# A change to a kernel

A Trainium2 kernel in Tile for eight cores. Each change is traced through the code before it is run; then its result is given, and at the end why.

## The inputs

From the reference program:

~~~python
kernel_name = 'mk_sandwich_d1_jaxref_r8_35064e'
~~~

The reference program's inputs, by name, type and shape, before any split over the cores:

~~~text
L0_attn_x: bfloat16 [8, 512, 128]
L0_attn_Wq: bfloat16 [128, 128]
L0_attn_bq: bfloat16 [128]
L0_attn_Wk: bfloat16 [128, 8]
L0_attn_bk: bfloat16 [8]
L0_attn_Wv: bfloat16 [128, 8]
L0_attn_bv: bfloat16 [8]
L0_attn_Wo: bfloat16 [128, 128]
L0_attn_bo: bfloat16 [128]
L0_ffn_Wqkv: bfloat16 [6, 128, 3072]
L0_ffn_q_scale: bfloat16 [6, 64]
L0_ffn_k_scale: bfloat16 [6, 64]
L0_ffn_Wo: bfloat16 [6, 1024, 128]
L0_ffn_ln_g: bfloat16 [6, 128]
L0_ffn_ln_b: bfloat16 [6, 128]
L0_ffn_W1: bfloat16 [6, 128, 682]
L0_ffn_b1: bfloat16 [6, 682]
L0_ffn_W2: bfloat16 [6, 341, 128]
L0_ffn_b2: bfloat16 [6, 128]
~~~

## The kernel

This version passes the check below.

~~~python
import ml_dtypes
import numpy as np
import concourse.bass as bass
import concourse.tile as tile
from concourse import mybir
BF = mybir.dt.bfloat16
F32 = mybir.dt.float32
ACT = mybir.ActivationFunctionType
ALU = mybir.AluOpType
AX = mybir.AxisListType
NOSYNC = mybir.DependencyInfo(mybir.DependencyClass.NoSync, mybir.DependencyReason.DATA)
S = 512
D = 128
NB = 4
DEPTH = 6
HID = 341
LN2_15 = float(15.0 * np.log(2.0))
def input_shard_spec():
    return {"L0_attn_x": (("core_a", "core_b", "hbm"), None, None)}
def _tables():
    half = np.arange(0, 64, 2, dtype=np.float64)
    inv = 1.0 / 10000.0 ** (half / 64)
    t = np.arange(S, dtype=np.float64)
    ang = inv[:, None] * t[None, :]
    base = (half + 0.4 * 64) / (1.4 * 64)
    scale = base[:, None] ** ((t[None, :] - S // 2) / 16.0)
    c, s = np.cos(ang), np.sin(ang)
    rep = lambda a: np.concatenate([a] * 4, 0)
    sg = lambda a: np.concatenate([-a, a, -a, a], 0)
    return np.stack([rep(c * scale), sg(s * scale), rep(c / scale), sg(s / scale)], 1).astype(ml_dtypes.bfloat16)
def _consts():
    k = np.arange(128)[:, None]
    q = np.arange(128)[None, :]
    ident = np.eye(128)
    band = np.where((q >= k) & (q <= k + 32), 0.0, -1e30)
    caus = np.where(q >= k, 0.0, -1e30)
    prev = np.full((128, 128), -1e30)
    r = np.arange(32)
    prev[96:128, 0:32] = np.where(r[None, :] <= r[:, None], 0.0, -1e30)
    cm = np.eye(128) - 1.0 / 128
    on = np.full((128, 128), 1.0 / 128)
    sel = np.zeros((128, 16, 32))
    for c in range(16):
        sel[0:64, c, c] = 1
        sel[64:128, c, 16 + c] = 1
    rm = np.zeros((128, 4))
    for p in range(128):
        rm[p, (p // 8) % 4] = 1
    b = np.concatenate([ident, band, caus, prev, cm, on, sel.reshape(128, 512)], 1)
    return b.astype(ml_dtypes.bfloat16), np.concatenate([np.eye(128), rm], 1).astype(np.float32)
class K:
    def __init__(self, tc, ins, outs):
        self.tc, self.nc, self.ins, self.outs = tc, tc.nc, ins, outs
    def load(self):
        nc, tc, I = self.nc, self.tc, self.ins
        cp = self.cp
        cb_np, cf_np = _consts()
        self.x_tok = cp.tile([128, NB, D], BF, name="x_tok")
        nc.sync.dma_start(self.x_tok[:], I["L0_attn_x"][0].rearrange("(b p) d -> p b d", p=128))
        cb = cp.tile([128, 6 * 128 + 512], BF, name="cb")
        nc.scalar.dma_start(cb[:], nc.inline_tensor(cb_np, name="cbd")[:])
        cf = cp.tile([128, 132], F32, name="cf")
        nc.scalar.dma_start(cf[:], nc.inline_tensor(cf_np, name="cfd")[:])
        v = lambda i: cb[:, 128 * i : 128 * (i + 1)]
        self.ident, self.band, self.caus, self.prevm, self.cm, self.on128 = [v(i) for i in range(6)]
        self.sel = cb[:, 768:1280].rearrange("p (c r) -> p c r", r=32)
        self.identf = cf[:, 0:128]
        self.rm = cf[:, 128:132]
        self.wq0 = cp.tile([128, 128], BF, name="wq0")
        nc.sync.dma_start(self.wq0[:], I["L0_attn_Wq"][:])
        self.wk0 = cp.tile([128, 16, 8], BF, name="wk0")
        self.wkv = cp.tile([128, 16], BF, name="wkv")
        nc.sync.dma_start(self.wkv[:, 0:8], I["L0_attn_Wk"][:])
        nc.sync.dma_start(self.wkv[:, 8:16], I["L0_attn_Wv"][:])
        self.wo0 = cp.tile([128, 128], BF, name="wo0")
        nc.sync.dma_start(self.wo0[:], I["L0_attn_Wo"][:])
        rows = cp.tile([1, 128 + 128 + 8 + 8], BF, name="rows0")
        nc.scalar.dma_start(rows[:, 0:128], I["L0_attn_bq"][:][None, :])
        nc.scalar.dma_start(rows[:, 128:256], I["L0_attn_bo"][:][None, :])
        nc.scalar.dma_start(rows[:, 256:264], I["L0_attn_bk"][:][None, :])
        nc.scalar.dma_start(rows[:, 264:272], I["L0_attn_bv"][:][None, :])
        self.bq0, self.bo0, self.bk0, self.bv0 = rows[:, 0:128], rows[:, 128:256], rows[:, 256:264], rows[:, 264:272]
        self.ones_row = cp.tile([1, 512], BF, name="ones_row")
        nc.vector.memset(self.ones_row[:], 1.0)
        self.eps = cp.tile([128, 2], F32, name="eps")
        nc.vector.memset(self.eps[:, 0:1], 1e-5)
        nc.vector.memset(self.eps[:, 1:2], LN2_15)
        self.tab0 = cp.tile([128, 4, S], BF, name="tab0")
        nc.scalar.dma_start(self.tab0[:], nc.inline_tensor(_tables(), name="tabd")[:])
        qs = cp.tile([128, 4, DEPTH], BF, name="qs")
        for j, nm in ((0, "L0_ffn_q_scale"), (2, "L0_ffn_k_scale")):
            a = I[nm].rearrange("l d -> d l")
            for hh in (0, 64):
                nc.gpsimd.dma_start(qs[hh : hh + 64, j, :], a[:])
                nc.gpsimd.dma_start(qs[hh : hh + 32, j + 1, :], a[32:64])
                nc.gpsimd.dma_start(qs[hh + 32 : hh + 64, j + 1, :], a[0:32])
        self.qs = cp.tile([128, 4, DEPTH], F32, name="qsf")
        nc.vector.tensor_copy(self.qs[:], qs[:])
        gb = cp.tile([128, 3, DEPTH], BF, name="gb")
        for j, nm in enumerate(("L0_ffn_ln_g", "L0_ffn_ln_b", "L0_ffn_b2")):
            nc.gpsimd.dma_start(gb[:, j, :], I[nm].rearrange("l d -> d l"))
        self.gb = gb
        self.gbf = cp.tile([128, 3, DEPTH], F32, name="gbf")
        nc.vector.tensor_copy(self.gbf[:], gb[:])
        self.wqkv, self.wo, self.w1, self.w2, self.b1 = {}, {}, {}, {}, {}
        for l in range(DEPTH):
            self.load_layer(l)
        self.wk_rep = cp.tile([128, 16, 8], BF, name="wk_rep")
        nc.vector.tensor_copy(self.wk_rep[:], self.wkv[:, None, 0:8].to_broadcast([128, 16, 8]))
        self.bk_rep = cp.tile([1, 16, 8], BF, name="bk_rep")
        nc.vector.tensor_copy(self.bk_rep[:], self.bk0[:, None, :].to_broadcast([1, 16, 8]))
        self.vaug = []
        for i in range(6):
            t = cp.tile([128, 16, 65], BF, name=f"vaug{i}")
            nc.gpsimd.memset(t[:, :, 64:65], 1.0)
            self.vaug.append(t)
        self.v0 = cp.tile([128, NB, 9], BF, name="v0")
        nc.gpsimd.memset(self.v0[:, :, 8:9], 1.0)
    def load_layer(self, l):
        if l >= DEPTH:
            return
        nc, I, wl = self.nc, self.ins, self.wl
        w = wl.tile([128, 3072], BF, name="wqkv")
        nc.sync.dma_start(w[:], I["L0_ffn_Wqkv"][l])
        wo = wl.tile([128, 8, 128], BF, name="wo")
        nc.sync.dma_start(wo[:], I["L0_ffn_Wo"][l].rearrange("(c p) d -> p c d", p=128))
        w1 = wl.tile([128, 2, 384], BF, name="w1")
        nc.gpsimd.memset(w1[:, :, HID:384], 0.0)
        nc.sync.dma_start(w1[:, :, 0:HID], I["L0_ffn_W1"][l].rearrange("p (g h) -> p g h", g=2))
        w2 = wl.tile([128, 3, 128], BF, name="w2")
        nc.gpsimd.memset(w2[64:128, 2, :], 0.0)
        nc.sync.dma_start(w2[:, 0:2, :], I["L0_ffn_W2"][l, 0:256].rearrange("(c p) d -> p c d", p=128))
        nc.sync.dma_start(w2[0 : HID - 256, 2, :], I["L0_ffn_W2"][l, 256:HID])
        b1 = wl.tile([1, 2, 384], BF, name="b1")
        nc.gpsimd.memset(b1[:], 0.0)
        nc.sync.dma_start(b1[:, :, 0:HID], I["L0_ffn_b1"][l].rearrange("(o g h) -> o g h", o=1, g=2))
        self.wqkv[l], self.wo[l], self.w1[l], self.w2[l], self.b1[l] = w, wo, w1, w2, b1
    def layer_prep(self, l):
        nc = self.nc
        tab = self.tp.tile([128, 4, S], BF, name="tab")
        for j in range(4):
            nc.gpsimd.tensor_scalar(tab[:, j, :], self.tab0[:, j, :], self.qs[:, j, l : l + 1], None, ALU.mult)
        w1 = self.w1[l]
        pt = [self.small.tile([1, 512], F32, name="sm") for _ in range(2)]
        b1g = self.tp.tile([1, 2, 384], BF, name="b1g")
        for g in range(2):
            nc.tensor.matmul(pt[g][:, 0:384], self.gb[:, 1, l : l + 1], w1[:, g, :], start=True, stop=True)
            nc.vector.tensor_tensor(b1g[:, g, :], pt[g][:, 0:384], self.b1[l][:, g, :], ALU.add)
        w1g = self.tp.tile([128, 2, 384], BF, name="w1g")
        nc.vector.tensor_scalar(w1g[:], w1[:], self.gbf[:, 0, l : l + 1], None, ALU.mult)
        return tab, b1g, w1g
    def qp(self):
        return self.qpool.tile([128, 8, 128], F32, name="qp")
    def bigp(self, name="big"):
        return self.big.tile([128, 8, 128], F32, name="big")
    def sm(self, shape, dt):
        return self.small.tile(shape, dt, name="sm")
    def ln_tok(self, src, name):
        nc = self.nc
        st = self.wp.tile([128, 6], F32, name="st")
        mv = self.wp.tile([128, 2], F32, name="mv")
        rs = self.wp.tile([128, 2], F32, name="rs")
        nc.vector.bn_stats(st[:], src)
        nc.vector.bn_aggr(mv[:], st[:])
        self.exp_act(rs[:, 0:1], mv[:, 1:2], ACT.Ln, bias=self.eps[:, 0:1])
        self.exp_act(rs[:, 1:2], rs[:, 0:1], ACT.Exp, scale=-0.5)
        return mv, rs
    def attn0(self):
        nc = self.nc
        big = lambda: self.bigp()
        xnT = self.ap.tile([128, S], BF, name="xnT")
        tp = self.sm([128, NB, 128], BF)
        for b in range(NB):
            mv, rs = self.ln_tok(self.x_tok[:, b, :], "a")
            xn = self.wp.tile([128, 128], BF, name="xn")
            nc.vector.tensor_scalar(xn[:], self.x_tok[:, b, :], mv[:, 0:1], rs[:, 1:2], ALU.subtract, ALU.mult)
            nc.tensor.transpose(tp[:, b, :], xn[:], self.ident)
        nc.vector.tensor_copy(xnT[:], tp[:].rearrange("p b t -> p (b t)"))
        qp = self.sm([128, S], F32)
        nc.tensor.matmul(qp[:], self.wq0[:], xnT[:], start=True, stop=False)
        nc.tensor.matmul(qp[:], self.bq0, self.ones_row[:], start=False, stop=True)
        qT = self.ap.tile([128, S], BF, name="qT")
        nc.scalar.copy(qT[:], qp[:])
        kp = self.sm([128, S], F32)
        nc.tensor.matmul(kp[:], self.wk_rep[:].rearrange("p a b -> p (a b)"), xnT[:], start=True, stop=False)
        nc.tensor.matmul(kp[:], self.bk_rep[:].rearrange("p a b -> p (a b)"), self.ones_row[:], start=False, stop=True)
        kz = self.ap.tile([128, 4, S], BF, name="kz")
        for v in range(4):
            nc.vector.tensor_scalar(kz[:, v, :], kp[:], self.rm[:, v : v + 1], None, ALU.mult)
        vp = self.sm([128, NB, 8], F32)
        for b in range(NB):
            nc.tensor.matmul(vp[:, b, :], xnT[:, b * 128 : (b + 1) * 128], self.wkv[:, 8:16], start=True, stop=False)
            nc.tensor.matmul(vp[:, b, :], self.ones_row[:, 0:128], self.bv0, start=False, stop=True)
        nc.vector.tensor_copy(self.v0[:, :, 0:8], vp[:])
        sc = 1.0 / float(np.sqrt(8.0).astype(np.float32))
        P = [self.ap.tile([128, 16, S - 128 * kb], BF, name=f"P0{kb}") for kb in range(NB)]
        for kb in range(NB):
            n = S - 128 * kb
            hpt = {0: 2, 1: 2, 2: 4, 3: 8}[kb]
            hpb = hpt // 2
            for h0 in range(0, 16, hpt):
                ps = big()
                flat = ps[:].rearrange("p a b -> p (a b)")
                for j in range(hpt):
                    h = h0 + j
                    g, v = h // 4, h % 4
                    bank, w = j // hpb, j % hpb
                    o = flat[:, bank * 512 + w * n : bank * 512 + (w + 1) * n]
                    nc.tensor.matmul(o, kz[32 * g : 32 * g + 32, v, kb * 128 : kb * 128 + 128], qT[32 * g : 32 * g + 32, kb * 128 : S],
                                     start=(w == 0), stop=False, skip_group_check=True)
                for j in range(hpt):
                    bank, w = j // hpb, j % hpb
                    o = flat[:, bank * 512 + w * n : bank * 512 + w * n + 128]
                    nc.tensor.matmul(o, self.ident, self.caus, start=False, stop=True, skip_group_check=True)
                src = ps[:].rearrange("p (a c) b -> p a (c b)", a=2)[:, :, 0 : hpb * n]
                dst = P[kb][:, h0 : h0 + hpt, :].rearrange("p (a c) n -> p a (c n)", a=2)
                self.exp_act(dst, src, ACT.Exp, scale=sc)
        x1 = self.x1
        xlT = self.sm([128, NB, 128], BF)
        for qb in range(NB):
            o = self.sm([128, 16, 9], F32)
            for h in range(16):
                for kb in range(qb + 1):
                    nc.tensor.matmul(o[:, h, :], P[kb][:, h, (qb - kb) * 128 : (qb - kb + 1) * 128], self.v0[:, kb, :],
                                     start=(h == 0 and kb == 0), stop=(kb == qb), skip_group_check=True)
            rd = self.den0[:, qb, :]
            nc.vector.reciprocal(rd, o[:, :, 8])
            on = self.wp.tile([128, 16, 8], BF, name="on0")
            nc.vector.tensor_tensor(on[:], o[:, :, 0:8], rd[:, :, None].to_broadcast([128, 16, 8]), ALU.mult)
            ot = self.sm([128, 128], BF)
            nc.tensor.transpose(ot[:], on[:].rearrange("p a b -> p (a b)"), self.ident)
            oT = self.wp.tile([128, 128], BF, name="oT0")
            nc.vector.tensor_copy(oT[:], ot[:])
            ap = self.sm([128, 128], F32)
            nc.tensor.matmul(ap[:], oT[:], self.wo0[:], start=True, stop=False)
            nc.tensor.matmul(ap[:], self.ones_row[:, 0:128], self.bo0, start=False, stop=True)
            mv, rs = self.ln_tok(ap[:], "b")
            ln = self.wp.tile([128, 128], F32, name="ln0")
            nc.vector.tensor_scalar(ln[:], ap[:], mv[:, 0:1], rs[:, 1:2], ALU.subtract, ALU.mult)
            nc.vector.tensor_tensor(x1[:, qb, :], ln[:], self.x_tok[:, qb, :], ALU.add)
            mv, rs = self.ln_tok(x1[:, qb, :], "c")
            xl = self.wp.tile([128, 128], F32, name="xl")
            nc.vector.tensor_scalar(xl[:], x1[:, qb, :], mv[:, 0:1], rs[:, 1:2], ALU.subtract, ALU.mult)
            zt = self.sm([128, 128], F32)
            nc.tensor.transpose(zt[:], xl[:], self.identf)
            nc.vector.tensor_copy(self.z[:, qb * 128 : (qb + 1) * 128], zt[:])
            self.shift(self.xs[0], qb)
    def new_xs(self):
        t = self.xp.tile([128, S + 4], BF, name="xs")
        self.nc.gpsimd.memset(t[64:128, 0:1], 0.0)
        return t
    def shift(self, xs, b, n=1):
        nc = self.nc
        lo, hi = b * 128, (b + n) * 128
        nc.gpsimd.tensor_copy(xs[0:64, lo:hi], self.z[0:64, lo:hi])
        nc.gpsimd.tensor_copy(xs[64:128, lo + 1 : hi + 1], self.z[64:128, lo:hi])
    def resid(self, ps, xs, lo, n, bias=None):
        nc = self.nc
        z = self.z
        def add(out, i0, i1, bs):
            if bias is None:
                nc.vector.tensor_tensor(out, i0, i1, ALU.add)
            else:
                nc.vector.scalar_tensor_tensor(out, i0, bs, i1, ALU.add, ALU.add)
        if xs is not None:
            for r, o in ((slice(64, 128), 1), (slice(0, 64), 0)):
                add(xs[r, lo + o : lo + o + n], ps[r, :], z[r, lo : lo + n], None if bias is None else bias[r])
        add(z[:, lo : lo + n], ps, z[:, lo : lo + n], bias)
    def exp_act(self, *a, **k):
        i = self.nc.scalar.activation(*a, **k)
        self.tc.add_manual_dep(i.ins, self.exp_table.ins.name, NOSYNC, reason="act table")
        self.exps.append(i)
        return i
    def gelu_act(self, *a, **k):
        i = self.nc.scalar.activation(*a, **k)
        for e in self.phase_exps:
            self.tc.add_manual_dep(i.ins, e.ins.name, NOSYNC, reason="act table")
        self.gelus.append(i)
        return i
    def load_exp_table(self):
        t = self.nc.scalar.preload_act_table_set("natural_log_exp_and_others")
        for g in self.gelus:
            self.tc.add_manual_dep(t.ins, g.ins.name, NOSYNC, reason="act table")
        self.gelus = []
        self.exps = []
        self.exp_table = t
    def qkv(self, l, hf, xs, tab):
        nc = self.nc
        lo = hf * 256
        xb = xs[:, lo : lo + 256]
        w = self.wqkv[l]
        raw = self.rawp.tile([128, 2, 8, 256], BF, name="raw")
        sw = self.rp.tile([128, 2, 8, 256], BF, name="sw")
        sq = self.sqp.tile([128, 2, 8, 256], BF, name="sq")
        for j in range(2):
            for u in range(2):
                ps = self.qp()
                pv = ps[:].rearrange("p (c a) t -> p c (a t)", a=2)
                for c in range(4):
                    k = j * 8 + 4 * u + c
                    nc.tensor.matmul(pv[:, c, :], w[:, k * 128 : (k + 1) * 128], xb, start=True, stop=True)
                rg = raw[:, j, 4 * u : 4 * u + 4, :]
                nc.scalar.copy(rg, pv)
                nc.gpsimd.tensor_tensor(sq[:, j, 4 * u : 4 * u + 4], rg, rg, ALU.mult)
            for g in range(4):
                nc.sync.dma_start(sw[32 * g : 32 * g + 32, j], raw[32 * (g ^ 1) : 32 * (g ^ 1) + 32, j])
        for b in (2 * hf, 2 * hf + 1):
            va = self.vaug[(l * 4 + b) % 6]
            vp = self.qp()
            for u in range(2):
                nc.tensor.matmul(vp[:, 4 * u : 4 * u + 4, :], xs[:, b * 128 : b * 128 + 128], w[:, 2048 + 512 * u : 2560 + 512 * u], start=True, stop=True)
            nc.scalar.copy(va[:, :, 0:64], vp[:].rearrange("p a (e d) -> p (a e) d", d=64))
        ssq = self.qp()[0:32, 0:2, :].rearrange("p a t -> p (a t)")
        for j in range(2):
            for c in range(8):
                nc.tensor.matmul(ssq, self.sel[:, j * 8 + c, :], sq[:, j, c, :], start=(j == 0 and c == 0), stop=(j == 1 and c == 7))
        lr = self.wp.tile([32, 2, 256], F32, name="lr")
        rb = self.wp.tile([32, 256], BF, name="rb")
        nc.vector.tensor_scalar(lr[:, 0], ssq, 1e-24, None, ALU.max)
        self.exp_act(lr[:, 1], lr[:, 0], ACT.Ln, scale=float(2.0**30))
        self.exp_act(rb[:], lr[:, 1], ACT.Exp, scale=-0.5, bias=self.eps[0:32, 1:2])
        rd = self.dp.tile([32, 256], BF, name="rd")
        nc.sync.dma_start(rd[:], rb[:])
        rbc = self.rp.tile([128, 2, 8, 256], BF, name="rbc")
        for hh in range(2):
            src = rd[16 * hh : 16 * hh + 16, :].rearrange("c t -> (c t)")[None, :].to_broadcast([64, 4096])
            nc.sync.dma_start(rbc[64 * hh : 64 * hh + 64].rearrange("p j c t -> p (j c t)"), src)
        for j in range(2):
            tb = lambda i: tab[:, 2 * j + i, None, lo : lo + 256].to_broadcast([128, 8, 256])
            nc.vector.tensor_tensor(raw[:, j], raw[:, j], tb(0), ALU.mult)
            nc.vector.tensor_tensor(sw[:, j], sw[:, j], tb(1), ALU.mult)
            nc.vector.tensor_tensor(raw[:, j], raw[:, j], sw[:, j], ALU.add)
            nc.vector.tensor_tensor(raw[:, j], raw[:, j], rbc[:, j], ALU.mult)
        if hf == 0:
            kp = self.kpp.tile([128, 8, 32], BF, name="kp")
            nc.gpsimd.tensor_copy(kp[:], raw[:, 1, :, 224:256])
            self.kprev[l] = kp
        return raw
    def attn(self, l, b, raw, xs_out):
        nc = self.nc
        lo = b * 128
        va = self.vaug[(l * 4 + b) % 6]
        q = raw[:, 0, :, (b % 2) * 128 : (b % 2) * 128 + 128]
        k = raw[:, 1, :, (b % 2) * 128 : (b % 2) * 128 + 128]
        if b == 2:
            kprev = self.kprev[l][:]
        elif b > 0:
            kprev = raw[:, 1, :, 96:128]
        vprev = self.vaug[(l * 4 + b - 1) % 6]
        P = self.pp.tile([128, 2, 2, 4, 128], BF, name="P")
        for u in range(2):
            ps = self.bigp()
            for hh in range(2):
                nc.tensor.matmul(ps[:, 4 * hh : 4 * hh + 4, :], self.ident, self.band[:, None, :].to_broadcast([128, 4, 128]),
                                 start=True, stop=False, skip_group_check=True)
            for cc in range(4):
                for hh in range(2):
                    r = slice(64 * hh, 64 * hh + 64)
                    nc.tensor.matmul(ps[:, 4 * hh + cc, :], k[r, 4 * u + cc, :], q[r, 4 * u + cc, :],
                                     start=False, stop=True, skip_group_check=True)
            self.exp_act(P[:, u].rearrange("p a c t -> p (a c) t"), ps[:], ACT.Exp, scale=8.0)
        if b > 0:
            pps = self.bigp()
            PP = self.pp.tile([128, 2, 8, 32], BF, name="PP")
            pv = pps[:].rearrange("p (a c) t -> p a (c t)", a=2)[96:128, :, 0:256].rearrange("p a (c t) -> p a c t", c=8)
            for hh in range(2):
                nc.tensor.matmul(pv[:, hh], self.ident[96:128, 96:128], self.prevm[96:128, None, 0:32].to_broadcast([32, 8, 32]),
                                 start=True, stop=False, skip_group_check=True, tile_position=(96, 96))
            for c in range(8):
                for hh in range(2):
                    r = slice(64 * hh, 64 * hh + 64)
                    nc.tensor.matmul(pv[:, hh, c, :], kprev[r, c, :], q[r, c, 0:32], start=False, stop=True,
                                     skip_group_check=True, tile_position=(64 * hh, 96))
            self.exp_act(PP[96:128], pv, ACT.Exp, scale=8.0)
        on = self.op.tile([128, 8, 2, 64], BF, name="on")
        for u in range(2):
            o = self.bigp()
            for hh in range(2):
                for cc in range(4):
                    s = 4 * hh + cc
                    h = 8 * u + 2 * cc + hh
                    nc.tensor.matmul(o[:, s, 0:65], P[:, u, hh, cc, :], va[:, h, :], start=(cc == 0), stop=(b == 0), skip_group_check=True)
            if b > 0:
                for hh in range(2):
                    for cc in range(4):
                        s = 4 * hh + cc
                        h = 8 * u + 2 * cc + hh
                        nc.tensor.matmul(o[0:32, s, 0:65], PP[96:128, hh, 4 * u + cc, :], vprev[96:128, h, :],
                                         start=False, stop=True, skip_group_check=True, tile_position=(96, 0))
            rd2 = self.den[:, l, b, u, :]
            nc.vector.reciprocal(rd2, o[:, :, 64])
            nc.vector.tensor_tensor(on[:, 4 * u : 4 * u + 4].rearrange("p c a d -> p a c d"),
                                    o[:, :, 0:64].rearrange("p (a c) d -> p a c d", a=2),
                                    rd2.rearrange("p (a c) -> p a c", a=2)[:, :, :, None].to_broadcast([128, 2, 4, 64]), ALU.mult)
        ot = self.sm([128, 8, 128], BF)
        for c in range(8):
            nc.tensor.transpose(ot[:, c, :], on[:, c].rearrange("p a d -> p (a d)"), self.ident)
        oT = self.op.tile([128, 8, 128], BF, name="oT")
        nc.vector.tensor_copy(oT[:], ot[:])
        wp = self.sm([128, 128], F32)
        for c in range(8):
            nc.tensor.matmul(wp[:], self.wo[l][:, c, :], oT[:, c, :], start=(c == 0), stop=(c == 7))
        self.resid(wp[:], xs_out, lo, 128)
    def ffn_ln(self, l, hf, xs):
        nc = self.nc
        lo = hf * 256
        xb = xs[:, lo : lo + 256]
        d = self.sm([128, 2, 256], F32)
        nc.tensor.matmul(d[:, 0], self.cm, xb, start=True, stop=True)
        ds = self.wp.tile([128, 256], BF, name="ds")
        dd = self.wp.tile([128, 256], F32, name="dd")
        nc.vector.tensor_copy(dd[:], d[:, 0])
        nc.scalar.activation(ds[:], d[:, 0], ACT.Square)
        nc.tensor.matmul(d[:, 1], self.on128, ds[:], start=True, stop=True)
        r = self.wp.tile([128, 2, 256], F32, name="lnr")
        self.exp_act(r[:, 0], d[:, 1], ACT.Ln, bias=self.eps[:, 0:1])
        self.exp_act(r[:, 1], r[:, 0], ACT.Exp, scale=-0.5)
        xn = self.fp.tile([128, 256], BF, name="xnf")
        nc.vector.tensor_tensor(xn[:], dd[:], r[:, 1], ALU.mult)
        return xn
    def ffn(self, l, hf, xn, xs_out, b1g, w1g):
        nc = self.nc
        lo = hf * 256
        pg = {}
        for g in (1, 0):
            pg[g] = self.bigp()[:].rearrange("p (c a) t -> p c (a t)", a=2)
            for c in range(3):
                o = pg[g][:, c, :]
                nc.tensor.matmul(o, b1g[:, g, 128 * c : 128 * c + 128], self.ones_row[:, 0:256], start=True, stop=False)
                nc.tensor.matmul(o, w1g[:, g, 128 * c : 128 * c + 128], xn[:], start=False, stop=True)
        ge = self.fp.tile([128, 3, 256], BF, name="ge")
        self.gelu_act(ge[:], pg[1][:, 0:3, :], ACT.Gelu)
        hm = self.fp.tile([128, 3, 256], BF, name="hm")
        nc.vector.tensor_tensor(hm[:], pg[0][:, 0:3, :], ge[:], ALU.mult)
        o = self.sm([128, 256], F32)
        for c in range(3):
            nc.tensor.matmul(o[:], self.w2[l][:, c, :], hm[:, c, :], start=(c == 0), stop=(c == 2))
        self.resid(o[:], xs_out, lo, 256, self.gbf[:, 2, l : l + 1])
    def final(self, b):
        nc = self.nc
        t = self.sm([128, 128], F32)
        nc.tensor.transpose(t[:], self.z[:, b * 128 : b * 128 + 128], self.identf)
        mv, rs = self.ln_tok(t[:], "f")
        ln = self.wp.tile([128, 128], F32, name="lnf")
        nc.vector.tensor_scalar(ln[:], t[:], mv[:, 0:1], rs[:, 1:2], ALU.subtract, ALU.mult)
        nc.vector.tensor_tensor(self.y[:, b, :], ln[:], self.x1[:, b, :], ALU.add)
    def compute(self):
        prep, raws, xs_ffn, xs_attn = {}, {}, {}, self.xs
        def start(l, hf):
            if l >= DEPTH:
                return
            if hf == 0:
                prep[l] = self.layer_prep(l)
                xs_ffn[l] = self.new_xs()
                if l + 1 < DEPTH:
                    xs_attn[l + 1] = self.new_xs()
            raws[l, hf] = self.qkv(l, hf, xs_attn[l], prep[l][0])
        start(0, 0)
        for l in range(DEPTH):
            for hf in range(2):
                for b in (2 * hf, 2 * hf + 1):
                    self.attn(l, b, raws[l, hf], xs_ffn[l])
                xn = self.ffn_ln(l, hf, xs_ffn[l])
                if hf == 0:
                    start(l, 1)
                else:
                    start(l + 1, 0)
                self.phase_exps = self.exps
                self.ffn(l, hf, xn, xs_attn.get(l + 1), prep[l][1], prep[l][2])
                self.load_exp_table()
        for b in range(NB):
            self.final(b)
def kernel(tc, ins, outs):
    nc = tc.nc
    k = K(tc, ins, outs)
    out = outs[0]
    import contextlib
    with contextlib.ExitStack() as es:
        P = lambda name, bufs, **kw: es.enter_context(tc.tile_pool(name=name, bufs=bufs, **kw))
        k.cp = P("consts", 1)
        k.big = P("big", 2, space=bass.MemoryType.PSUM)
        k.qpool = P("qp", 1, space=bass.MemoryType.PSUM)
        k.small = P("small", 2, space=bass.MemoryType.PSUM)
        k.dp = P("dr", 4, space=bass.MemoryType.DRAM)
        k.wl = P("wl", DEPTH)
        k.tp = P("tp", 2)
        k.xp = P("xp", 6)
        k.wp = P("wp", 2)
        k.kpp = P("kpp", 3)
        k.fp = P("fp", 2)
        k.load()
        k.z = k.cp.tile([128, S], F32, name="z")
        k.x1 = k.cp.tile([128, NB, 128], F32, name="x1")
        k.y = k.cp.tile([128, NB, 128], BF, name="y")
        k.den0 = k.cp.tile([128, NB, 16], F32, name="den0")
        k.den = k.cp.tile([128, DEPTH, NB, 2, 8], F32, name="den")
        k.gelus, k.exps, k.phase_exps, k.kprev = [], [], [], {}
        k.load_exp_table()
        k.xs = {0: k.new_xs()}
        with tc.tile_pool(name="ap", bufs=1) as k.ap:
            k.attn0()
        W = lambda name, bufs: tc.tile_pool(name=name, bufs=bufs)
        with W("rp", 1) as k.rp, W("pp", 2) as k.pp, W("rawp", 2) as k.rawp, W("sqp", 1) as k.sqp, W("op", 2) as k.op:
            k.compute()
        ep = P("ep", 1)
        every = ep.tile([128, 8, NB * 128], BF, name="every")
        with tc.collective(replica_groups=[list(range(8))], shared_outs=[every[:]], sems=1) as cc:
            (recv,) = cc.sems
            cc.remote_dma_broadcast_einops(every[:], k.y[:].rearrange("p b d -> p (b d)"), remote_sem=recv, repeat="R p f -> S p R f")
            cc.wait_inc(recv, 16, acquire=[every[:]])
        for r in range(8):
            nc.sync.dma_start(out=out[r].rearrange("(b p) d -> p b d", p=128), in_=every[:, r, :].rearrange("p (b d) -> p b d", b=NB))
~~~

## The check

Each version is built for the chip and then run in the instruction-level simulator with its race detector on. The run must end, and the outputs must be finite and agree with the reference within bounds. A version can fail by a data race, a semaphore race, a deadlock, NaN or inf, wrong values, a read of memory that it has not written, or a refusal by the build. The simulator fills memory that was never written with NaN and refuses most reads of bytes that still belong to an earlier tile. Tile gives a tile its slot at its first write; tiles of one tag take their slots in the order in which the code first writes them, while other ready work may be reordered; a deadlock over slots is found when the kernel is built. The race detector takes semaphore waits and drains, with what follows from them, as order. Queue order serves between TensorE's matmuls and transposes, except in the row-tile case below; on another engine it does not order a compute instruction's write after an earlier compute instruction's read, whatever the distance. It also counts as data races, when nothing orders them, two engines on one PSUM bank and 32-partition quadrant, reads included; two matmuls from different row tiles of one tiling mode into one bank and quadrant; and two Pool instructions in which different Q7 cores both read or both write the same 16 partitions, the cores being counted from each operand's start partition. A wait on an engine's compute instruction covers its earlier compute instructions. Most reads of SBUF or PSUM bytes last written under another tensor's name are refused, padding included.

## Change 1, to the kernel above

~~~diff
--- before.py
+++ after.py
@@ -141,16 +141,19 @@
         for j in range(4):
             nc.gpsimd.tensor_scalar(tab[:, j, :], self.tab0[:, j, :], self.qs[:, j, l : l + 1], None, ALU.mult)
         w1 = self.w1[l]
-        pt = [self.small.tile([1, 512], F32, name="sm") for _ in range(2)]
-        b1g = self.tp.tile([1, 2, 384], BF, name="b1g")
+        pt = self.sm([128, 2, 3], F32)
         for g in range(2):
-            nc.tensor.matmul(pt[g][:, 0:384], self.gb[:, 1, l : l + 1], w1[:, g, :], start=True, stop=True)
-            nc.vector.tensor_tensor(b1g[:, g, :], pt[g][:, 0:384], self.b1[l][:, g, :], ALU.add)
+            for c in range(3):
+                hs = slice(128 * c, 128 * c + 128)
+                nc.tensor.matmul(pt[:, g, c : c + 1], w1[:, g, hs], self.gb[:, 1, l : l + 1], start=(g == 0 and c == 0), stop=False, skip_group_check=True)
+                nc.tensor.matmul(pt[:, g, c : c + 1], self.b1[l][:, g, hs], self.ones_row[:, 0:1], start=False, stop=True, skip_group_check=True)
+        b1g = self.tp.tile([128, 2, 3], F32, name="b1g")
+        nc.vector.tensor_copy(b1g[:], pt[:])
         w1g = self.tp.tile([128, 2, 384], BF, name="w1g")
         nc.vector.tensor_scalar(w1g[:], w1[:], self.gbf[:, 0, l : l + 1], None, ALU.mult)
         return tab, b1g, w1g
     def qp(self):
-        return self.qpool.tile([128, 8, 128], F32, name="qp")
+        return self.qpool.tile([128, 2, 256], F32, name="qp")
     def bigp(self, name="big"):
         return self.big.tile([128, 8, 128], F32, name="big")
     def sm(self, shape, dt):
@@ -293,24 +296,17 @@
         sw = self.rp.tile([128, 2, 8, 256], BF, name="sw")
         sq = self.sqp.tile([128, 2, 8, 256], BF, name="sq")
         for j in range(2):
-            for u in range(2):
+            for u in range(4):
                 ps = self.qp()
-                pv = ps[:].rearrange("p (c a) t -> p c (a t)", a=2)
-                for c in range(4):
-                    k = j * 8 + 4 * u + c
-                    nc.tensor.matmul(pv[:, c, :], w[:, k * 128 : (k + 1) * 128], xb, start=True, stop=True)
-                rg = raw[:, j, 4 * u : 4 * u + 4, :]
-                nc.scalar.copy(rg, pv)
-                nc.gpsimd.tensor_tensor(sq[:, j, 4 * u : 4 * u + 4], rg, rg, ALU.mult)
+                for c in range(2):
+                    k = j * 8 + 2 * u + c
+                    nc.tensor.matmul(ps[:, c, :], w[:, k * 128 : (k + 1) * 128], xb, start=True, stop=True)
+                rg = raw[:, j, 2 * u : 2 * u + 2, :]
+                nc.scalar.copy(rg, ps[:])
+                nc.gpsimd.tensor_tensor(sq[:, j, 2 * u : 2 * u + 2], rg, rg, ALU.mult)
             for g in range(4):
                 nc.sync.dma_start(sw[32 * g : 32 * g + 32, j], raw[32 * (g ^ 1) : 32 * (g ^ 1) + 32, j])
-        for b in (2 * hf, 2 * hf + 1):
-            va = self.vaug[(l * 4 + b) % 6]
-            vp = self.qp()
-            for u in range(2):
-                nc.tensor.matmul(vp[:, 4 * u : 4 * u + 4, :], xs[:, b * 128 : b * 128 + 128], w[:, 2048 + 512 * u : 2560 + 512 * u], start=True, stop=True)
-            nc.scalar.copy(va[:, :, 0:64], vp[:].rearrange("p a (e d) -> p (a e) d", d=64))
-        ssq = self.qp()[0:32, 0:2, :].rearrange("p a t -> p (a t)")
+        ssq = self.qp()[0:32, 0, :]
         for j in range(2):
             for c in range(8):
                 nc.tensor.matmul(ssq, self.sel[:, j * 8 + c, :], sq[:, j, c, :], start=(j == 0 and c == 0), stop=(j == 1 and c == 7))
@@ -325,28 +321,33 @@
         for hh in range(2):
             src = rd[16 * hh : 16 * hh + 16, :].rearrange("c t -> (c t)")[None, :].to_broadcast([64, 4096])
             nc.sync.dma_start(rbc[64 * hh : 64 * hh + 64].rearrange("p j c t -> p (j c t)"), src)
-        for j in range(2):
-            tb = lambda i: tab[:, 2 * j + i, None, lo : lo + 256].to_broadcast([128, 8, 256])
-            nc.vector.tensor_tensor(raw[:, j], raw[:, j], tb(0), ALU.mult)
-            nc.vector.tensor_tensor(sw[:, j], sw[:, j], tb(1), ALU.mult)
-            nc.vector.tensor_tensor(raw[:, j], raw[:, j], sw[:, j], ALU.add)
-            nc.vector.tensor_tensor(raw[:, j], raw[:, j], rbc[:, j], ALU.mult)
+        for b in (2 * hf, 2 * hf + 1):
+            va = self.vaug[(l * 4 + b) % 6]
+            for u in range(2):
+                vp = self.qp()[:].rearrange("p a t -> p (a t)")
+                nc.tensor.matmul(vp, xs[:, b * 128 : b * 128 + 128], w[:, 2048 + 512 * u : 2560 + 512 * u], start=True, stop=True)
+                nc.scalar.copy(va[:, 8 * u : 8 * u + 8, 0:64], vp.rearrange("p (e d) -> p e d", d=64))
+        halves = [(j, slice(4 * u, 4 * u + 4)) for j in range(2) for u in range(2)]
+        for j, cs in halves:
+            tb = lambda i: tab[:, 2 * j + i, None, lo : lo + 256].to_broadcast([128, 4, 256])
+            nc.vector.tensor_tensor(raw[:, j, cs], raw[:, j, cs], tb(0), ALU.mult)
+            nc.vector.tensor_tensor(sw[:, j, cs], sw[:, j, cs], tb(1), ALU.mult)
+            nc.vector.tensor_tensor(raw[:, j, cs], raw[:, j, cs], sw[:, j, cs], ALU.add)
+        for j, cs in halves:
+            nc.vector.tensor_tensor(raw[:, j, cs], raw[:, j, cs], rbc[:, j, cs], ALU.mult)
         if hf == 0:
             kp = self.kpp.tile([128, 8, 32], BF, name="kp")
             nc.gpsimd.tensor_copy(kp[:], raw[:, 1, :, 224:256])
             self.kprev[l] = kp
         return raw
-    def attn(self, l, b, raw, xs_out):
-        nc = self.nc
-        lo = b * 128
-        va = self.vaug[(l * 4 + b) % 6]
+    def scores(self, l, b, raw):
+        nc = self.nc
         q = raw[:, 0, :, (b % 2) * 128 : (b % 2) * 128 + 128]
         k = raw[:, 1, :, (b % 2) * 128 : (b % 2) * 128 + 128]
         if b == 2:
             kprev = self.kprev[l][:]
         elif b > 0:
             kprev = raw[:, 1, :, 96:128]
-        vprev = self.vaug[(l * 4 + b - 1) % 6]
         P = self.pp.tile([128, 2, 2, 4, 128], BF, name="P")
         for u in range(2):
             ps = self.bigp()
@@ -360,18 +361,25 @@
                                      start=False, stop=True, skip_group_check=True)
             self.exp_act(P[:, u].rearrange("p a c t -> p (a c) t"), ps[:], ACT.Exp, scale=8.0)
         if b > 0:
-            pps = self.bigp()
             PP = self.pp.tile([128, 2, 8, 32], BF, name="PP")
-            pv = pps[:].rearrange("p (a c) t -> p a (c t)", a=2)[96:128, :, 0:256].rearrange("p a (c t) -> p a c t", c=8)
+            pv = self.sm([128, 2, 8, 32], F32)[96:128]
             for hh in range(2):
                 nc.tensor.matmul(pv[:, hh], self.ident[96:128, 96:128], self.prevm[96:128, None, 0:32].to_broadcast([32, 8, 32]),
-                                 start=True, stop=False, skip_group_check=True, tile_position=(96, 96))
+                                 start=(hh == 0), stop=False, skip_group_check=True, tile_position=(96, 96))
             for c in range(8):
                 for hh in range(2):
                     r = slice(64 * hh, 64 * hh + 64)
                     nc.tensor.matmul(pv[:, hh, c, :], kprev[r, c, :], q[r, c, 0:32], start=False, stop=True,
                                      skip_group_check=True, tile_position=(64 * hh, 96))
             self.exp_act(PP[96:128], pv, ACT.Exp, scale=8.0)
+        else:
+            PP = None
+        return P, PP
+    def pv_wo(self, l, b, P, PP, xs_out):
+        nc = self.nc
+        lo = b * 128
+        va = self.vaug[(l * 4 + b) % 6]
+        vprev = self.vaug[(l * 4 + b - 1) % 6]
         on = self.op.tile([128, 8, 2, 64], BF, name="on")
         for u in range(2):
             o = self.bigp()
@@ -396,7 +404,7 @@
         for c in range(8):
             nc.tensor.transpose(ot[:, c, :], on[:, c].rearrange("p a d -> p (a d)"), self.ident)
         oT = self.op.tile([128, 8, 128], BF, name="oT")
-        nc.vector.tensor_copy(oT[:], ot[:])
+        nc.scalar.copy(oT[:], ot[:])
         wp = self.sm([128, 128], F32)
         for c in range(8):
             nc.tensor.matmul(wp[:], self.wo[l][:, c, :], oT[:, c, :], start=(c == 0), stop=(c == 7))
@@ -426,12 +434,13 @@
             pg[g] = self.bigp()[:].rearrange("p (c a) t -> p c (a t)", a=2)
             for c in range(3):
                 o = pg[g][:, c, :]
-                nc.tensor.matmul(o, b1g[:, g, 128 * c : 128 * c + 128], self.ones_row[:, 0:256], start=True, stop=False)
-                nc.tensor.matmul(o, w1g[:, g, 128 * c : 128 * c + 128], xn[:], start=False, stop=True)
+                nc.tensor.matmul(o, w1g[:, g, 128 * c : 128 * c + 128], xn[:], start=True, stop=True)
         ge = self.fp.tile([128, 3, 256], BF, name="ge")
-        self.gelu_act(ge[:], pg[1][:, 0:3, :], ACT.Gelu)
         hm = self.fp.tile([128, 3, 256], BF, name="hm")
-        nc.vector.tensor_tensor(hm[:], pg[0][:, 0:3, :], ge[:], ALU.mult)
+        for c in range(3):
+            self.gelu_act(ge[:, c], pg[1][:, c, :], ACT.Gelu, bias=b1g[:, 1, c : c + 1])
+        for c in range(3):
+            nc.vector.scalar_tensor_tensor(hm[:, c], pg[0][:, c, :], b1g[:, 0, c : c + 1], ge[:, c], ALU.add, ALU.mult)
         o = self.sm([128, 256], F32)
         for c in range(3):
             nc.tensor.matmul(o[:], self.w2[l][:, c, :], hm[:, c, :], start=(c == 0), stop=(c == 2))
@@ -446,20 +455,25 @@
         nc.vector.tensor_tensor(self.y[:, b, :], ln[:], self.x1[:, b, :], ALU.add)
     def compute(self):
         prep, raws, xs_ffn, xs_attn = {}, {}, {}, self.xs
-        def start(l, hf):
-            if l >= DEPTH:
-                return
-            if hf == 0:
+        def prepare(l):
+            if l < DEPTH:
                 prep[l] = self.layer_prep(l)
                 xs_ffn[l] = self.new_xs()
                 if l + 1 < DEPTH:
                     xs_attn[l + 1] = self.new_xs()
-            raws[l, hf] = self.qkv(l, hf, xs_attn[l], prep[l][0])
+        def start(l, hf):
+            if l < DEPTH:
+                raws[l, hf] = self.qkv(l, hf, xs_attn[l], prep[l][0])
+        prepare(0)
         start(0, 0)
         for l in range(DEPTH):
             for hf in range(2):
-                for b in (2 * hf, 2 * hf + 1):
-                    self.attn(l, b, raws[l, hf], xs_ffn[l])
+                b0, b1 = 2 * hf, 2 * hf + 1
+                raw = raws[l, hf]
+                p0 = self.scores(l, b0, raw)
+                p1 = self.scores(l, b1, raw)
+                self.pv_wo(l, b0, *p0, xs_ffn[l])
+                self.pv_wo(l, b1, *p1, xs_ffn[l])
                 xn = self.ffn_ln(l, hf, xs_ffn[l])
                 if hf == 0:
                     start(l, 1)
@@ -468,6 +482,8 @@
                 self.phase_exps = self.exps
                 self.ffn(l, hf, xn, xs_attn.get(l + 1), prep[l][1], prep[l][2])
                 self.load_exp_table()
+                if hf == 0:
+                    prepare(l + 1)
         for b in range(NB):
             self.final(b)
 def kernel(tc, ins, outs):
@@ -479,7 +495,7 @@
         P = lambda name, bufs, **kw: es.enter_context(tc.tile_pool(name=name, bufs=bufs, **kw))
         k.cp = P("consts", 1)
         k.big = P("big", 2, space=bass.MemoryType.PSUM)
-        k.qpool = P("qp", 1, space=bass.MemoryType.PSUM)
+        k.qpool = P("qp", 2, space=bass.MemoryType.PSUM)
         k.small = P("small", 2, space=bass.MemoryType.PSUM)
         k.dp = P("dr", 4, space=bass.MemoryType.DRAM)
         k.wl = P("wl", DEPTH)
~~~

### Trace

1. Hunks in order.
 - `layer_prep`: one `sm` bank `pt` [128,2,3] F32 replaces two row tiles. `b1g` becomes [128,2,3] F32, filled by twelve one-column matmuls and a copy.
 - `qp`: shape becomes [128,2,256] F32, one bank.
 - `qkv`: four one-bank projection trips per `j`; the `va` fill moves after the `rbc` DMAs, one bank per `u`; rotary arithmetic is split into halves.
 - `attn` splits into `scores` and `pv_wo`. `pv` moves from a two-bank `big` tile to a one-bank `sm` tile, with `start=(hh == 0)`. The `oT` copy moves to ScalarE.
 - `ffn`: bias enters through `gelu_act(bias=...)` and `scalar_tensor_tensor`.
 - `compute`: `prepare` is separated from `start`, and both score blocks precede both `pv_wo` calls.
 - `kernel`: the `qp` pool gets 2 bufs.

2. PSUM space. `big` is 8·128·4 = 4096 bytes, two banks, times 2 = 4. `qp` is 2·256·4 = 2048 bytes, one bank, times 2 = 2. `small` is one bank times 2 = 2. The sum is 8 banks, the whole memory, as before (4 + 2 + 2). The space closes exactly.

3. `pt` accumulation. Does the single start lose a sum? At g=0, c=0 the first matmul starts and clears the bank's bits on all four quadrants, since M=128. Its partner, K=1 from `b1`, adds to column 0. At g=0, c=1, column 1 has a clear bit, so the `w1` product overwrites and the `b1` product adds. The last trip, g=1, c=2, uses hs = 256:384. `load_layer` zeroes columns 341 to 383 of `w1` and all of `b1` before its DMAs, so no NaN enters. `tensor_copy` then reads all six columns. The K=128 and K=1 matmuls use different tiling modes, so the stated rule on row tiles of one mode does not catch them. This closes.

4. Bias operands. `b1g[:, 1, c : c + 1]` is a [128,1] F32 SBUF pointer, legal as an activation bias. The Vector line `scalar_tensor_tensor(hm[:, c], pg[0][:, c, :], b1g[:, 0, c : c + 1], ge[:, c], ...)` has one PSUM tensor and one SBUF tensor, within the one-PSUM-input limit. It computes (p + b0)·gelu, the same function as before. ScalarE on `pg[1]` and VectorE on `pg[0]` use different `big` tiles, so different banks. Closed.

5. `qkv`. For j=0, u=3, k = 6 and 7, and `raw[:, 0, 6:8]` receives them; for j=1, u=3, k = 14 and 15. All 16 chunks are covered. `ssq` is `[0:32, 0, :]`, 256 columns. `vp` holds 512 columns for each u, copied into heads 8u to 8u+7, so both halves of `va` are written before `pv_wo` reads them in code order. The all-ones column 64 is left alone. The split rotary writes chunks 0:4 and 4:8 for both j before the `rbc` product, with the same arithmetic. Closed.

6. Slots under the reordered calls. `P` and `PP` have 2 slots each; `p0` and `p1` hold at most both, and the `pv_wo` calls use them up before the next `scores`. `tab`, `b1g` and `w1g` have 2 slots: `prepare(l + 1)` runs after half 0 of layer l, so l and l+1 are live and l−1 has finished. `raw` has 2 slots: after both `pv_wo` calls, `start` fills the other one. No cycle appears.

7. `pv` bits. `self.sm([128, 2, 8, 32], F32)[96:128]` is 2·8·32·4 = 2048 bytes per partition: both `hh` halves lie in one bank. The hh=0 mask matmul clears the bits of quadrant 3 and writes columns 0 to 255. The hh=1 mask, with start off, finds bits clear on 256 to 511 and overwrites. A second start would have cleared the bits of the first half; the change avoids that. The numbers therefore survive if the writes are ordered.

8. `pv` row tiles. Are the products ordered? The loop issues, for each c and hh, `tile_position=(64 * hh, 96)` with operands on partitions `64 * hh` to `64 * hh + 63`. Trip b=1, c=0, hh=0 uses rows 0 to 63 and writes columns 0 to 31. The very next, hh=1, uses rows 64 to 127 and writes columns 256 to 287. Both use the same tiling, 64 rows by 32 columns, at column tile 96, so both write quadrant 3.

9. In the earlier code, `pps[:].rearrange("p (a c) t -> p a (c t)", a=2)` gave each hh 512 fp32 columns, a whole bank, of which 256 were used; row tile 0 wrote one bank and row tile 64 the other. Now the distance is 256 columns, 1024 bytes, inside one 2 KiB bank. The Trainium skill's PSUM page says different row tiles may not access one bank at the same time, that software must order them, and that measured pairs in one bank and quadrant raise the collision error. Disjoint columns do not help.

10. Does any line order the pair? No instruction of another engine stands between hh=0 and hh=1, and there is no data dependence between them, as their columns differ. The Trainium skill's Tile-independent engine page describes row-tiled matmuls starting about 4 ns apart and running concurrently; queue order does not serve across row tiles of one tiling mode that write one bank and quadrant. The Tile dependency tracking gives two TensorE instructions queue order only, so no wait arises. The pair repeats for c = 0 to 7, ending at c=7 with columns 224 to 255 and 480 to 511, and for b = 1, 2, 3 in each of the six layers.

11. Contrast with the main scores: `ps[:, 4 * hh + cc, :]` puts hh=0 in bank 0 and hh=1 in bank 1, so those row tiles stay apart. The last changed line, the ScalarE copy of `ot`, reads PSUM after the transposes through a tracked dependency.

12. Weighing. Space, slots, operands and bias arithmetic close. The remaining fault is the two row tiles writing one bank and quadrant in `scores`, which occurs on every schedule, first at layer 0, b=1. The forecast is a data race of the PSUM bank kind, with no earlier refusal by the build found.

Verdict before the run: it fails with a data race (chance of passing: 4 in 100).

### Result

The version failed with a data race.

~~~text
concourse.bass_interp.WorkerRaceCondition: Worker process crashed during simulation: 1 (exit code 1), 2 (exit code 1), 3 (exit code 1), 4 (exit code 1), 5 (exit code 1), 6 (exit code 1), 7 (exit code 1), 8 (exit code 1)
Worker 1 raised bass_rust.PsumBankConflict: PSUM bank conflict (core 0): PE WRITE(sm_1030) and the earlier PE WRITE(sm_1030) both use PSUM bank 7, partitions 96-127, and nothing orders them: the earlier instruction is PE instruction #850 and engine PE is only synchronized with PE instructions through #812. PSUM collision: two Tensor Engine matmuls from different row tiles (stationary operands at SBUF partitions 0 and 64, tiling mode 64x32) write the same PSUM bank quadrant (partitions 96-127 and 96-127) without ordering. The PE array runs different row tiles of one tiling mode concurrently; on [cut]
Prior Instruction I-1033 :  PE Matmult out=[dt.float32@sm_1030_set+49152:[[512, 32], [1, 32]]] in=[dt.bfloat16@raw_871_set+128:[[4096, 64], [1, 32]], dt.bfloat16@raw_871_set+2144:[[4096, 64], [1, 32]]] start_tensor_calc=False stop_tensor_calc=True tile_size=(64, 32) tile_position=(0, 96) ldweights=False  layer=timed_kernel
Current Instruction I-1034 :  PE Matmult out=[dt.float32@sm_1030_set+49408:[[512, 32], [1, 32]]] in=[dt.bfloat16@raw_871_set+262272:[[4096, 64], [1, 32]], dt.bfloat16@raw_871_set+264288:[[4096, 64], [1, 32]]] start_tensor_calc=False stop_tensor_calc=True tile_size=(64, 32) tile_position=(64, 96) ldweights=False  layer=timed_kernel
Prior Instruction Traceback:
File "kernel.py", line 520, in kernel
k.compute()
File "kernel.py", line 474, in compute
p1 = self.scores(l, b1, raw)
File "kernel.py", line 372, in scores
nc.tensor.matmul(pv[:, hh, c, :], kprev[r, c, :], q[r, c, 0:32], start=False, stop=True,
Curren
~~~

## Trying a fix

Steps 8 to 10 found it: I-1033 at tile position (0, 96) and I-1034 at (64, 96) write `sm_1030` 256 columns apart, both in bank 7, partitions 96-127, and PE is synchronized only through #812, before #850.

~~~diff
--- before.py
+++ after.py
@@ -363,8 +363,9 @@
         if b > 0:
             PP = self.pp.tile([128, 2, 8, 32], BF, name="PP")
-            pv = self.sm([128, 2, 8, 32], F32)[96:128]
+            pps = self.bigp()
+            pv = pps[:].rearrange("p (a c) t -> p a (c t)", a=2)[96:128, :, 0:256].rearrange("p a (c t) -> p a c t", c=8)
             for hh in range(2):
                 nc.tensor.matmul(pv[:, hh], self.ident[96:128, 96:128], self.prevm[96:128, None, 0:32].to_broadcast([32, 8, 32]),
-                                 start=(hh == 0), stop=False, skip_group_check=True, tile_position=(96, 96))
+                                 start=True, stop=False, skip_group_check=True, tile_position=(96, 96))
             for c in range(8):
                 for hh in range(2):
~~~

Each `hh` again gets its own bank, so row tiles 0 and 64 never share one, and each bank needs its own start. PSUM stays at 4 + 2 + 2 = 8 banks. `pps` takes a `big` slot that the exponential after it frees, so no slot cycle appears. The first failure came at `p1`, so `pv_wo`, `ffn` and the second `prepare` had probably not all run; a hidden fault there is the remaining risk. Chance of passing: 88 in 100.

The patched version passed the check.

The run confirms that `scores` passes with `pps` over two banks and a start for each `hh`, and with the rest of change 1 in place; the patched version was not run on a chip. The patch cures the fault: the two row tiles write different banks, so no wait between them is needed. It gives up the one-bank `sm` tile for `pv`, which again takes a two-bank `big` slot.

## Why change 1 failed

The deciding rule, given by the message and the Trainium skill's PSUM page, is that two row tiles of one tiling mode must not write one bank and quadrant unordered, even at disjoint columns. Before the change, `pps = self.bigp()` with its `a=2` view protected this loop. A chip would be harmed too: that page measured error 1004 for such writes at four or more fp32 columns per matmul, and these write 32.

The trace in hindsight. Steps 8 to 10 decided it, and they hold: they name the two row tiles, the distance inside one bank and the missing order. Step 11 misnames the copy of `ot` as the last changed line, since `ffn`, `compute` and `kernel` change after it; the verdict does not rest on that. Step 7 was right that the accumulate bits alone would not spoil the sums. The patched version keeps the rest of the change and passes the check; that supports steps 2 to 6 on space, bias, slots and the reordered calls, though it settles nothing about the chip.

To carry over. When a change packs outputs of matmuls with different row positions into a smaller PSUM tile, compute each output's bank and quadrant: two row tiles of one tiling mode must not write one bank and quadrant without explicit ordering, even at disjoint columns.
